# A change to a kernel

A Trainium2 kernel in raw Bass. Each change is traced through the code before it is run; then its result is given, and at the end why.

## The inputs

From the reference program:

~~~python
kernel_name = 'mk_flamingo_gated_d2_seqx_r4_6d6212'
~~~

The reference program's inputs, by name, type and shape:

~~~text
x: float32 [32, 100, 256]
ctx_1024: float32 [32, 361, 256]
g_xattn: float32 [2]
g_ffn: float32 [2]
L0_xattn_Wq: float32 [256, 256]
L0_xattn_bq: float32 [256]
L0_xattn_Wk: float32 [256, 256]
L0_xattn_bk: float32 [256]
L0_xattn_Wv: float32 [256, 256]
L0_xattn_bv: float32 [256]
L0_xattn_Wo: float32 [256, 256]
L0_xattn_bo: float32 [256]
L0_ffn_gru_w_ih: float32 [3072, 256]
L0_ffn_gru_w_hh: float32 [3072, 1024]
L0_ffn_expr_w: float32 [1024, 256]
L0_ffn_ctx_w: float32 [1024, 256]
L0_ffn_ctx_b: float32 [1024]
L0_ffn_gate_w: float32 [8, 512, 256]
L0_ffn_up_w: float32 [8, 512, 256]
L0_ffn_down_w: float32 [8, 256, 512]
L0_ffn_shared_gate_w: float32 [512, 256]
L0_ffn_shared_up_w: float32 [512, 256]
L0_ffn_shared_down_w: float32 [256, 512]
L1_ffn_router_w: float32 [256, 8]
L1_ffn_w1: float32 [8, 256, 1024]
L1_ffn_b1: float32 [8, 1024]
L1_ffn_w2: float32 [8, 1024, 256]
L1_ffn_b2: float32 [8, 256]
~~~

## The kernel

This version passes the check below. Parts that the changes do not touch are left out, as marked.

~~~python
from contextlib import ExitStack
import concourse.bass as bass
from concourse import mybir
F32 = mybir.dt.float32
BF16 = mybir.dt.bfloat16
I32 = mybir.dt.int32
U32 = mybir.dt.uint32
ALU = mybir.AluOpType
ACT = mybir.ActivationFunctionType
AX = mybir.AxisListType
P = 128
B, S, DIM = 32, 100, 256
KV, KC = 361, 121
KVP = 3 * KC
KLAST = KV - 2 * KC
KT = DIM // P
# ... lines 17 to 19 left out
class Chain:
    def __init__(self, engine, semaphore, start=0):
        self.engine, self.semaphore, self.value = engine, semaphore, start
    def step(self, instruction):
        self.value = self.value + 1
        instruction.then_inc(self.semaphore, 1)
        self.engine.wait_ge(self.semaphore, self.value)
def repeat(engine, count, turn_of):
# ... lines 28 to 33 stand in the diff
        stats = ctx.enter_context(nc.sbuf_tensor(f"stats_{stage}", [S, GROUP, 6], F32))
        mean_var = ctx.enter_context(nc.sbuf_tensor(f"mean_var_{stage}", [S, GROUP, 2], F32))
        stats_done = ctx.enter_context(nc.semaphore(f"stats_done_{stage}"))
        aggregated = ctx.enter_context(nc.semaphore(f"aggregated_{stage}"))
        taken = ctx.enter_context(nc.semaphore(f"taken_{stage}"))
        root_ready = ctx.enter_context(nc.semaphore(f"root_ready_{stage}"))
# ... lines 40 to 61 left out
def normalize(nc, out, rows, mean, rstd, b):
    return nc.vector.tensor_scalar(out, rows, mean[:, bass.ds(b, 1)], rstd[:, bass.ds(b, 1)], ALU.subtract, ALU.mult)
def load_rows(nc, stage, rows, source):
    with ExitStack() as ctx:
        rows_in = ctx.enter_context(nc.semaphore(f"rows_in_{stage}"))
        block = ctx.enter_context(nc.Block())
        @block.sync
        def _(sp):
            for n in range(4):
                some = slice(n * B // 4, (n + 1) * B // 4)
# ... lines 72 to 125 stand in the diff
        block = ctx.enter_context(nc.Block())
        @block.gpsimd
        def _(pool):
            nc.gpsimd.memset(ident[:, :], 0.0).then_inc(filled, 1)
            nc.gpsimd.memset(neg_ident[:, :], 0.0).then_inc(filled, 1)
# ... lines 131 to 137 left out
def pipelined(engine, count, turn_of):
    turn_of(0, 0, True, False)
    with engine.Fori(1, count // 2) as i:
# ... lines 141 to 143 left out
def attention(nc, rows, mean, rstd, ctxT, wqT, wkT, bqk, wvT, bv, woT, bo, g_xattn, x1, ident, neg_ident,
              whh, whhT, whh_in, to_clear, cleared_rows):
    with ExitStack() as ctx:
        def sb(name, shape, dt=F32):
            return ctx.enter_context(nc.sbuf_tensor("att_" + name, shape, dt))
        def ps(name):
            return ctx.enter_context(nc.psum_tensor("att_" + name, [P, 512], F32))
        def sem(name):
            return ctx.enter_context(nc.semaphore("att_" + name))
# ... lines 153 to 161 left out
        c_in = [sb(f"c_in{u}", [P, KT, KVP]) for u in range(2)]
        xn = sb("xn", [S, DIM])
# ... lines 164 to 183 left out
        gate_ready, cleared, bias_ready = sem("gate_ready"), sem("cleared"), sem("bias_ready")
        xn_ready, bias_added = sem("xn_ready"), sem("bias_added")
# ... lines 186 to 200 left out
        def _(sp):
# ... lines 202 to 205 left out
            def turn_of(i):
                for u in range(2):
                    b = 2 * i + u
                    if not isinstance(i, int):
                        sp.wait_ge(v_ready, 3 * b - 3)
                    sp.dma_start(c_in[u][:], ctxT[bass.ds(b, 1)].rearrange("a p k n -> (a p) k n")).then_inc(ctx_arrived[u], 16)
            repeat(sp, B // 2, turn_of)
        @block.gpsimd
        def _(pool):
            nc.gpsimd.memset(v[:], 0.0).then_inc(cleared, 1)
            nc.gpsimd.memset(neg_max[:], 0.0).then_inc(cleared, 1)
            nc.gpsimd.memset(zero_rows[:], 0.0).then_inc(cleared, 1)
            pool.wait_ge(cleared, 3)
            nc.gpsimd.memset(v[:, :, :, HD:HD + 1], 1.0).then_inc(cleared, 1)
# ... lines 220 to 225 left out
            def store(b):
                pool.wait_ge(x1_ready, b + 1)
                pool.dma_start(x1[bass.ds(b, 1)].rearrange("a s d -> (a s) d"), rows_of(b)).then_inc(stored, 16)
            def turn_of(b, u, first, last):
                pool.wait_ge(xn_ready, b + 1)
                nc.gpsimd.tensor_tensor(rows_of(b), rows_of(b), bo_gated[0:S, :], ALU.add).then_inc(bias_added, 1)
                if not first:
                    store(b - 1)
# ... lines 234 to 238 left out
        def _(act):
# ... lines 240 to 243 left out
            def xnT_out(b):
                act.wait_ge(xnT_psum, b + 1)
                nc.scalar.copy(xnT[:].rearrange("p k s -> p (k s)"), misc[:, 0:KT * S]).then_inc(xnT_ready, 1)
            def finish_before(b):
                act.wait_ge(o_psum, b + 1)
                nc.scalar.copy(att[:].rearrange("p c s -> p (c s)"), outs[:, 0:HG * S]).then_inc(att_ready, 1)
                act.wait_ge(attnT_psum, b + 1)
                nc.scalar.copy(attnT[:].rearrange("p k s -> p (k s)"), misc[:, 0:KT * S]).then_inc(attnT_ready, 1)
# ... lines 252 to 256 left out
            def turn_of(b, u, first, last):
                if not first:
                    finish_before(b - 1)
                if not last:
                    xnT_out(b + 1)
                    keys_out(b + 1, 1 - u, 0)
                for c in range(HG):
                    for pair in range(2):
                        act.wait_ge(t_psum, PAIRS * b + 2 * c + pair + 1)
                        nc.scalar.activation(probs[c % 2][:, 2 * pair:2 * pair + 2, :], score[pair][0:KC, :, 0:3 * S],
                                             ACT.Exp, scale=HD ** -0.5).then_inc(p_ready, 1)
                    if c + 1 < HG and not last:
                        keys_out(b + 1, 1 - u, c + 1)
# ... lines 270 to 458 left out
EXPERTS, RD = 8, 128
# ... lines 460 to 466 left out
def gru(nc, whh, whh_in, wihT, hT, wcT, ctx_b, weT, states, stat, ident):
    with ExitStack() as ctx:
        def sb(name, shape, dt=F32):
            return ctx.enter_context(nc.sbuf_tensor("gru_" + name, shape, dt))
        def ps(name):
            return ctx.enter_context(nc.psum_tensor("gru_" + name, [P, 512], F32))
        def sem(name):
            return ctx.enter_context(nc.semaphore("gru_" + name))
# ... lines 475 to 488 left out
        ps_rz, ps_n, ps_x = ps("ps_rz"), ps("ps_n"), ps("ps_x")
# ... lines 490 to 495 left out
        turned, stateT_ready = sem("state_turned"), [sem("stateT0_ready"), sem("stateT1_ready")]
# ... lines 497 to 540 left out
            def turn_of(it):
                for j in range(STEPS):
                    u = (j + 1) % 2
                    sp.wait_ge(h_ready, STEPS * it + j + 2)
                    sp.dma_start(states[bass.ds(it, 1), j].rearrange("a b (q n) -> (a q) b n", q=4), h[u][:]).then_inc(stored[u], 16)
                for u in range(2):
                    sp.wait_ge(stored[u], 16 * 2 * it + 32)
                sp.wait_ge(prod_ready, 4 * it)
                sp.dma_start(routed[:].rearrange("p e d -> p (e d)"),
                             states[bass.ds(it, 1)].rearrange("a j b n -> (a j b) n")).then_inc(routed_in, 16)
# ... lines 551 to 569 left out
            def turn_of(i):
                for u in range(2):
                    it = 2 * i + u
                    pool.wait_ge(gates_ready, 2 * STEPS * it)
                    pool.wait_ge(e_done, STEPS * it)
                    take_inputs(it + 1, 1 - u)
                    products(it)
# ... lines 577 to 668 left out
            def turn_of(i):
                for u in range(2):
                    steps(2 * i + u, u)
# ... lines 672 to 684 left out
        def sb(name, shape, dt=F32):
            return ctx.enter_context(nc.sbuf_tensor("route_" + name, shape, dt))
        def sem(name):
            return ctx.enter_context(nc.semaphore("route_" + name))
# ... lines 689 to 843 left out
def expert_tiles(nc, moe_in, moe_out, gu, dn, tile_expert, shared_in, experts_in, ident, slot, h_all, h_in):
    with ExitStack() as ctx:
        def sb(name, shape, dt=F32):
            return ctx.enter_context(nc.sbuf_tensor("moe_" + name, shape, dt))
        def ps(name):
            return ctx.enter_context(nc.psum_tensor("moe_" + name, [P, 512], F32))
        def sem(name):
            return ctx.enter_context(nc.semaphore("moe_" + name))
        xs = [sb(f"xs{u}", [P, DIM]) for u in range(2)]
        xT = [sb(f"xT{u}", [P, KT, P]) for u in range(2)]
# ... lines 854 to 857 left out
        ps_x, ps_m, ps_y = ps("ps_x"), ps("ps_m"), ps("ps_y")
# ... lines 859 to 861 left out
        xs_in, x_turned, xT_ready = [sem("xs_in0"), sem("xs_in1")], sem("x_turned"), sem("xT_ready")
        g_done, u_done, act_ready, mid_ready = sem("g_done"), sem("u_done"), sem("act_ready"), sem("mid_ready")
        m_turned, midT_ready, y_done, y_ready = sem("m_turned"), sem("midT_ready"), sem("y_done"), sem("y_ready")
        y_stored = [sem("y_stored0"), sem("y_stored1")]
        block = ctx.enter_context(nc.Block())
        LAST = MOE_TILES - 1
# ... lines 868 to 877 left out
            def turn_of(n, u):
                sp.wait_ge(x_turned, n + 1)
                load(n + 2, u)
                store(n - 1, 1 - u)
# ... lines 882 to 928 left out
            def turn_of(n, u):
                act.wait_ge(mid_ready, n - 1)
                gate_of(n, u)
                take_y(n - 1, 1 - u, False)
                take_x(n + 1, 1 - u)
# ... lines 934 to 949 left out
            def turn_of(n, u, first, last):
                if not first:
                    take_mid(n - 1)
                product(n, u)
# ... lines 954 to 956 left out
        def _(pe):
            def expert_of(n):
                return nc.tensor.value_load(tile_expert[0:1, bass.ds(n, 1)], min_val=0, max_val=EXPERTS)
            def turn_x(n, u, count):
                pe.wait_ge(xs_in[u], count)
                pe.wait_ge(xT_ready, n)
# ... lines 963 to 983 left out
            def turn_of(n, u, e_before, e, first=False, last=False):
                pe.wait_ge(xT_ready, n + 1)
# ... lines 986 to 991 left out
                if not first:
                    if not isinstance(n, int) or n > 1:
                        pe.wait_ge(y_ready, n - 1)
# ... lines 995 to 997 left out
            def two_tiles(i):
                before, here, after = expert_of(2 * i - 2), expert_of(2 * i - 1), expert_of(2 * i)
# ... lines 1000 to 1010 left out
            before, here = expert_of(LAST - 1), expert_of(LAST)
            turn_of(LAST, 1, before, here, last=True)
            turn_mid(LAST, 1)
            pe.wait_ge(y_ready, LAST)
            down(LAST, here)
def combine(nc, moe_out, x1, weight, slot, gate, x2):
    with ExitStack() as ctx:
        def sb(name, shape, dt=F32):
            return ctx.enter_context(nc.sbuf_tensor("mix_" + name, shape, dt))
        def sem(name):
            return ctx.enter_context(nc.semaphore("mix_" + name))
# ... lines 1022 to 1075 left out
BANDS = 4
BAND = -(-KV // BANDS)
LAST_BAND = KV - (BANDS - 1) * BAND
DSTEPS = S + BANDS - 1
FAR = 1.0e30
# ... lines 1081 to 1170 stand in the diff
                    pe.wait_ge(ctx_in[u], 16 * i + 16)
# ... lines 1172 to 1178 stand in the diff
            return ctx.enter_context(nc.sbuf_tensor("align_" + name, shape, dt))
        def sem(name):
            return ctx.enter_context(nc.semaphore("align_" + name))
        cost = sb("cost", [P, DSTEPS + 2, BAND + 1])
        least = sb("least", [P, BAND])
        back = sb("back", [P, 2, DSTEPS + 1, BAND + 1], BF16)
        up = sb("up", [P, DSTEPS + 1, BAND + 1], BF16)
        path_words = (DSTEPS + 1) * (BAND + 1)
        path = table[:].rearrange("p s n -> p (s n)").bitcast(BF16)[:, 0:path_words].rearrange("p (s n) -> p s n", n=BAND + 1)
        moved = sb("moved", [P, 2, BAND + 1], BF16)
        entry = sb("entry", [P, BAND], BF16)
        ident16 = sb("ident16", [P, P], BF16)
        ps_p = [ctx.enter_context(nc.psum_tensor(f"ps_p{u}", [P, 512], BF16)) for u in range(2)]
        set_up, own, edge = sem("a_set_up"), sem("align_own"), sem("align_edge")
        path_ready, path_turned, path_kept = sem("path_ready"), sem("path_turned"), sem("path_kept")
        block = ctx.enter_context(nc.Block())
        @block.gpsimd
        def _(pool):
            nc.gpsimd.memset(cost[:, 0:1, :], FAR).then_inc(set_up, 1)
            nc.gpsimd.memset(cost[:, 1:, 0:1], FAR).then_inc(set_up, 1)
# ... lines 1199 to 1206 left out
        def _(dve):
# ... lines 1208 to 1210 left out
            def forward(s):
                dve.wait_ge(edge, EDGE * s)
                here, after = cost[:, bass.ds(s, 1), :], cost[:, bass.ds(s + 1, 1), :]
                v.tensor_tensor(least[:].unsqueeze(1), here[:, :, 0:BAND], here[:, :, 1:BAND + 1], ALU.min).then_inc(own, 1)
# ... lines 1215 to 1219 left out
                for r in range(1, BANDS):
                    v.tensor_copy(cost[band(r), bass.ds(s + 2, 1), 0:1], after[band(r - 1), :, BAND:BAND + 1]).then_inc(edge, 1)
            for s in range(DSTEPS):
                forward(s)
            dve.wait_ge(edge, EDGE * DSTEPS)
            chain = Chain(dve, own, OWN * DSTEPS)
            before, at = cost[:, 0:DSTEPS, :], cost[:, 1:DSTEPS + 1, :]
# ... lines 1227 to 1239 left out
            own_before = OWN * DSTEPS + 8 + 2 * (BANDS - 1)
            def backward(n, more=True):
                ahead, here = path[:, bass.ds(n, 1), :], path[:, bass.ds(n + 1, 1), :]
                dve.wait_ge(edge, EDGE * (n + DSTEPS))
                v.tensor_tensor(moved[:], ahead.to_broadcast([P, 2, BAND + 1]),
                                back[:, :, bass.ds(n, 1), :].rearrange("p k a n -> p k (a n)"), ALU.mult).then_inc(own, 1)
                dve.wait_ge(own, own_before + OWN * n + 1)
                v.tensor_tensor(entry[:], moved[:, 0, 0:BAND], moved[:, 1, 1:BAND + 1], ALU.add).then_inc(own, 1)
                dve.wait_ge(own, own_before + OWN * n + 2)
                v.tensor_tensor_scan(here[:, :, 1:BAND + 1].rearrange("p a n -> p (a n)"),
                                     up[:, bass.ds(n + 1, 1), 0:BAND].rearrange("p a n -> p (a n)"), entry[:],
                                     here[:, :, 0:1].rearrange("p a n -> p (a n)"), ALU.mult, ALU.add).then_inc(path_ready, 1)
                dve.wait_ge(path_ready, n + 1)
                if more:
                    for r in range(BANDS - 1):
                        v.tensor_copy(path[band(r), bass.ds(n + 2, 1), 0:1], here[band(r + 1), :, BAND:BAND + 1]).then_inc(edge, 1)
            for n in range(DSTEPS):
                backward(n, more=n + 1 < DSTEPS)
        @block.tensor
        def _(pe):
            pe.wait_ge(set_up, 8)
            def turn_of(i):
# ... lines 1262 to 1268 stand in the diff
            pe.wait_ge(path_ready, DSTEPS)
            pe.wait_ge(path_kept, DSTEPS - 1)
            nc.tensor.transpose(ps_p[0][0:BAND, 0:P], path[:, DSTEPS, 1:BAND + 1], ident16[:, :]).then_inc(path_turned, 1)
        @block.scalar
        def _(act):
            def turn_of(i):
                for u in range(2):
                    n = 2 * i + u
                    act.wait_ge(path_turned, n + 1)
                    nc.scalar.copy(on_path[:, bass.ds(DSTEPS - 1 - n, 1), :].rearrange("p a n -> p (a n)"), ps_p[u][0:BAND, 0:P]).then_inc(path_kept, 1)
            repeat(act, DSTEPS // 2, turn_of)
            act.wait_ge(path_turned, DSTEPS)
            nc.scalar.copy(on_path[:, 0, :], ps_p[0][0:BAND, 0:P]).then_inc(path_kept, 1)
            act.wait_ge(path_kept, DSTEPS)
def add_aligned(nc, rows, ctx_rows, on_path, g_xattn, gate):
    AHEAD = 4
    with ExitStack() as ctx:
        def sb(name, shape, dt=F32):
            return ctx.enter_context(nc.sbuf_tensor("add_" + name, shape, dt))
        def sem(name):
            return ctx.enter_context(nc.semaphore("add_" + name))
        c_rows = [sb(f"e_ctx{u}", [BAND, BANDS, DIM]) for u in range(AHEAD)]
        pick = [sb(f"pick{u}", [BAND, BANDS, S]) for u in range(AHEAD)]
        ps_e = [ctx.enter_context(nc.psum_tensor(f"e_ps{u}", [P, 512], F32)) for u in range(AHEAD)]
        ctx_in = [sem(f"e_ctx_in{u}") for u in range(AHEAD)]
        gate_in, gate_ready, pick_ready, summed, added = sem("e_gate_in"), sem("e_gate_ready"), sem("pick_ready"), sem("e_summed"), sem("e_added")
        block = ctx.enter_context(nc.Block())
        @block.sync
        def _(sp):
            sp.dma_start(gate[:, :], g_xattn.partition_broadcast(P)).then_inc(gate_in, 16)
            def turn_of(i):
                for u in range(AHEAD):
                    b = AHEAD * i + u
                    if not isinstance(i, int):
                        sp.wait_ge(summed, b - AHEAD + 1)
                    sp.dma_start(c_rows[u][:], ctx_rows[bass.ds(b, 1)].rearrange("a n r d -> (a n) r d")).then_inc(ctx_in[u], 16)
            repeat(sp, B // AHEAD, turn_of)
        @block.scalar
        def _(act):
            act.wait_ge(gate_in, 16)
            nc.scalar.activation(gate[:, :], gate[:, :], ACT.Tanh).then_inc(gate_ready, 1)
            def turn_of(i):
                for u in range(AHEAD):
                    b = AHEAD * i + u
                    if not isinstance(i, int):
                        act.wait_ge(summed, b - AHEAD + 1)
                    for r in range(BANDS):
                        nc.scalar.copy(pick[u][:, r, :], on_path[:, r:r + S, bass.ds(B * r + b, 1)].rearrange("p s a -> p (s a)")).then_inc(pick_ready, 1)
            repeat(act, B // AHEAD, turn_of)
        @block.tensor
        def _(pe):
            def turn_of(i):
                for u in range(AHEAD):
                    b = AHEAD * i + u
                    pe.wait_ge(pick_ready, BANDS * b + BANDS)
                    pe.wait_ge(ctx_in[u], 16 * i + 16)
                    if not isinstance(i, int):
                        pe.wait_ge(added, b - AHEAD + 1)
                    for r in range(BANDS):
                        last = nc.tensor.matmul(ps_e[u][0:S, 0:DIM], pick[u][:, r, :], c_rows[u][:, r, :],
                                                start=(r == 0), stop=(r == BANDS - 1))
                    last.then_inc(summed, 1)
            repeat(pe, B // AHEAD, turn_of)
        @block.vector
        def _(dve):
            dve.wait_ge(gate_ready, 1)
            def turn_of(i):
                for u in range(AHEAD):
                    b = AHEAD * i + u
                    dve.wait_ge(summed, b + 1)
                    x_b = rows[:, bass.ds(b, 1), :].rearrange("p a n -> p (a n)")
                    nc.vector.scalar_tensor_tensor(x_b, ps_e[u][0:S, 0:DIM], gate[0:S, 1:2], x_b, ALU.mult, ALU.add).then_inc(added, 1)
            repeat(dve, B // AHEAD, turn_of)
            dve.wait_ge(added, B)
F2 = 1024
F2C = F2 // P
# ... lines 1345 to 1359 stand in the diff
        best = sb("r_best", [S, B])
        index = sb("r_index", [S, B])
        total = sb("r_total", [S, EXPERTS, B])
        upto = sb("r_upto", [S, EXPERTS, B])
        zeros = sb("r_zeros", [S, B])
        place = sb("r_place", [S, B])
        inside = sb("r_inside", [S, B])
# ... lines 1367 to 1378 stand in the diff
        def _(sp):
            sp.dma_start(wr[:], router).then_inc(router_in, 16)
            sp.wait_ge(router_in, 16)
        @block.gpsimd
        def _(pool):
            nc.gpsimd.iota(token_i[:], pattern=[[S, B]], base=TOKENS, channel_multiplier=1).then_inc(filled, 1)
            nc.gpsimd.memset(zeros[:], 0.0).then_inc(filled, 1)
            pool.wait_ge(filled, 2)
            nc.gpsimd.tensor_copy(token[:], token_i[:]).then_inc(filled, 1)
        @block.tensor
# ... lines 1389 to 1407 stand in the diff
            nc.tensor.matmul(ps_total[0:S, 0:B * EXPERTS], ones[0:S, 0:S], flat, start=True, stop=True).then_inc(ranked, 1)
# ... lines 1409 to 1421 stand in the diff
        @block.vector
        def _(dve):
# ... lines 1424 to 1438 stand in the diff
            v.tensor_tensor(logit[:], logit[:], every(best), ALU.subtract).then_inc(exp_in, 1)
            dve.wait_ge(exp_out, 1)
            chain.step(v.tensor_reduce(inside[:], logit[:], AX.X, ALU.add))
            chain.step(v.reciprocal(keep_gate[:], inside[:]))
            chain.step(v.tensor_scalar(keep_gate[:], keep_gate[:], gate[0:S, 1:2], None, ALU.mult))
            chain.step(v.tensor_reduce(best[:], logit[:], AX.X, ALU.max))
            chain.step(v.tensor_tensor(work[:], logit[:], every(best), ALU.is_lt))
# ... lines 1446 to 1468 left out
def dispatch(nc, xn_all, slot_put, buffer):
    with ExitStack() as ctx:
        put = ctx.enter_context(nc.semaphore("dispatched"))
# ... lines 1472 to 1478 left out
def capacity_experts(nc, buffer, result, w1, b1, w2, b2, ident):
    with ExitStack() as ctx:
        def sb(name, shape, dt=F32):
            return ctx.enter_context(nc.sbuf_tensor("cap_" + name, shape, dt))
        def ps(name):
            return ctx.enter_context(nc.psum_tensor("cap_" + name, [P, 512], F32))
        def sem(name):
            return ctx.enter_context(nc.semaphore("cap_" + name))
# ... lines 1487 to 1490 left out
        x = [sb(f"f_x{u}", [S, CT, DIM]) for u in range(2)]
        xT = sb("f_xT", [P, KT, CAPACITY])
        mid = sb("f_mid", [P, F2C, CAPACITY])
        y = [sb(f"f_y{u}", [S, CT, DIM]) for u in range(2)]
        ps_x = [ps(f"f_ps_x{u}") for u in range(KT)]
# ... lines 1496 to 1499 left out
        turned, xT_ready, m_done, mid_ready, y_done, y_ready = (sem("f_turned"), sem("f_xT_ready"), sem("f_m_done"),
                                                               sem("f_mid_ready"), sem("f_y_done"), sem("f_y_ready"))
        block = ctx.enter_context(nc.Block())
        def one(dram, e):
            return dram[bass.ds(e, 1)]
        @block.sync
        def _(sp):
            sp.dma_start(b1_sb[:], b1).then_inc(bias_in, 16)
# ... lines 1508 to 1514 stand in the diff
                    sp.dma_start(b2_sb[u][:], one(b2, e).rearrange("a n -> (a n)").partition_broadcast(S)).then_inc(loaded[u], 16)
            repeat(sp, EXPERTS // 2, turn_of)
            sp.wait_ge(bias_in, 16)
        @block.gpsimd
        def _(pool):
            def turn_of(i):
                for u in range(2):
                    e = 2 * i + u
                    pool.wait_ge(y_ready, CT * e + CT)
                    pool.dma_start(result[bass.ds(e * CAPACITY, CAPACITY), :].rearrange("(c s) d -> s c d", s=S), y[u][:]).then_inc(stored[u], 16)
            repeat(pool, EXPERTS // 2, turn_of)
# ... lines 1526 to 1528 left out
        def _(pe):
            def turn_of(i):
                for u in range(2):
                    e = 2 * i + u
                    pe.wait_ge(loaded[u], 64 * i + 64)
                    pe.wait_ge(xT_ready, KT * e)
                    for k in range(KT):
                        for c in range(CT):
                            last = nc.tensor.transpose(ps_x[k][:, c * S:(c + 1) * S], x[u][:, c, k * P:(k + 1) * P], ident[0:S, 0:S])
                        last.then_inc(turned, 1)
                    pe.wait_ge(xT_ready, KT * e + KT)
# ... lines 1540 to 1550 left out
                    for c in range(CT):
                        if c >= 2:
                            pe.wait_ge(y_ready, CT * e + c - 1)
                        else:
                            pe.wait_ge(y_ready, CT * e)
# ... lines 1556 to 1561 left out
        def _(act):
            act.wait_ge(bias_in, 16)
            def turn_of(i):
                for u in range(2):
                    e = 2 * i + u
                    act.wait_ge(y_done, CT * e)
                    for f in range(F2C):
                        act.wait_ge(m_done, F2C * e + f + 1)
                        nc.scalar.activation(mid[:, f, :], ps_m[f % 2][:, 0:CAPACITY], ACT.Relu,
                                             bias=b1_sb[:, bass.ds(e, 1), f:f + 1].rearrange("p a n -> p (a n)")).then_inc(mid_ready, 1)
            repeat(act, EXPERTS // 2, turn_of)
        @block.vector
        def _(dve):
            def turn_of(i):
                for u in range(2):
                    e = 2 * i + u
                    dve.wait_ge(m_done, F2C * e)
                    for k in range(KT):
                        dve.wait_ge(turned, KT * e + k + 1)
                        nc.vector.tensor_copy(xT[:, k, :], ps_x[k][:, 0:CAPACITY]).then_inc(xT_ready, 1)
                    dve.wait_ge(stored[u], 16 * i)
                    dve.wait_ge(loaded[u], 64 * i + 64)
                    for c in range(CT):
                        dve.wait_ge(y_done, CT * e + c + 1)
                        nc.vector.tensor_tensor(y[u][:, c, :], ps_y[c % 2][0:S, 0:DIM], b2_sb[u][:], ALU.add).then_inc(y_ready, 1)
            repeat(dve, EXPERTS // 2, turn_of)
def finish(nc, rows, result, slot_get, keep_gate, out):
    with ExitStack() as ctx:
        N = 8
        got = [ctx.enter_context(nc.sbuf_tensor(f"got{u}", [S, DIM], F32)) for u in range(N)]
        got_in = [ctx.enter_context(nc.semaphore(f"got_in{u}")) for u in range(N)]
        out_ready = ctx.enter_context(nc.semaphore("out_ready"))
        out_stored = ctx.enter_context(nc.semaphore("out_stored"))
# ... lines 1595 to 1609 left out
        def _(sp):
            def turn_of(b):
                sp.wait_ge(out_ready, b + 1)
                sp.dma_start(out[bass.ds(b, 1)].rearrange("a s d -> (a s) d"),
                             rows[:, bass.ds(b, 1), :].rearrange("p a n -> p (a n)")).then_inc(out_stored, 16)
            repeat(sp, B, turn_of)
            sp.wait_ge(out_stored, 16 * B)
def constants_for_routing(nc, below, iota_e, iota_s):
    with ExitStack() as ctx:
        counted_e = ctx.enter_context(nc.sbuf_tensor("counted_e", [P, TILES, EXPERTS], I32))
        counted_s = ctx.enter_context(nc.sbuf_tensor("counted_s", [S, B, EXPERTS], I32))
        counted = ctx.enter_context(nc.semaphore("counted"))
# ... lines 1622 to 1633 left out
def clear_semaphores(nc):
    numbers = sorted(nc.released_uncleared_semaphores)
    starts = [n for n in numbers if n - 1 not in numbers]
    with nc.Block() as block:
        @block.gpsimd
        def _(pool):
            for first in starts:
# ... lines 1641 to 1646 stand in the diff
    def dram(name, shape):
        return nc.dram_tensor(name, shape, F32, kind="Internal").ap()
    x1 = dram("x1", (B, S, DIM))
    x2 = dram("x2", (B, S, DIM))
# ... lines 1651 to 1660 left out
    with ExitStack() as ctx:
        def sb(stack, name, shape, dt=F32, **more):
            return stack.enter_context(nc.sbuf_tensor(name, shape, dt, **more))
# ... lines 1664 to 1671 left out
        whh_in = ctx.enter_context(nc.semaphore("whh_in"))
        cleared_rows = ctx.enter_context(nc.semaphore("cleared_rows"))
        shared_in = ctx.enter_context(nc.semaphore("shared_in"))
        experts_in = ctx.enter_context(nc.semaphore("experts_in"))
        h_in = ctx.enter_context(nc.semaphore("h_in"))
# ... lines 1677 to 1711 left out
        with ExitStack() as alignment:
            on_path = sb(alignment, "on_path", [BAND, DSTEPS, P], BF16)
            with ExitStack() as tables:
                table = sb(tables, "table", [P, DSTEPS, BAND])
# ... lines 1716 to 1728 left out
def layouts(i):
# ... lines 1730 to 1737 left out
    ctxT = np.zeros((B, P, KT, KVP), i["ctx_1024"].dtype)
# ... lines 1739 to 1778 left out
~~~

## The check

Each version is built for the chip and then run in the instruction-level simulator with its race detector on. The run must end, and the outputs must be finite and agree with the reference within bounds. A version can fail by a data race, a semaphore race, a deadlock, NaN or inf, wrong values, a read of memory that it has not written, or a refusal by the build. The simulator fills memory that was never written with NaN and refuses most reads of bytes that still belong to an earlier tile.

## Change 1, to the kernel above

~~~diff
--- before.py
+++ after.py
@@ -28,6 +28,9 @@
     turn_of(0)
     with engine.Fori(1, count) as i:
         turn_of(i)
+def reused(engine, semaphore, i, u, of, per=1):
+    if not isinstance(i, int):
+        engine.wait_ge(semaphore, per * (of * (i - 1) + u + 1))
 def row_statistics(nc, stage, rows, mean, rstd):
     with ExitStack() as ctx:
         GROUP = 8
@@ -72,54 +75,55 @@
                 sp.dma_start(rows[:, some, :], source[some].rearrange("b s d -> s b d")).then_inc(rows_in, 16)
             sp.wait_ge(rows_in, 4 * 16)
 def normalized_rows_out(nc, rows, mean, rstd, h_rows, hT, ident):
+    AT_ONCE = 4
     with ExitStack() as ctx:
-        h = [ctx.enter_context(nc.sbuf_tensor(f"h{u}", [S, DIM], F32)) for u in range(2)]
-        turned = [ctx.enter_context(nc.psum_tensor(f"turned{u}", [P, 512], F32)) for u in range(2)]
+        h = [ctx.enter_context(nc.sbuf_tensor(f"h{u}", [S, DIM], F32)) for u in range(AT_ONCE)]
+        turned = [ctx.enter_context(nc.psum_tensor(f"turned{u}", [P, 512], F32)) for u in range(AT_ONCE)]
         h_ready = ctx.enter_context(nc.semaphore("h_ready"))
-        h_stored = [ctx.enter_context(nc.semaphore(f"h_stored{u}")) for u in range(2)]
+        h_stored = [ctx.enter_context(nc.semaphore(f"h_stored{u}")) for u in range(AT_ONCE)]
         h_turned = ctx.enter_context(nc.semaphore("h_turned"))
         hT_ready = ctx.enter_context(nc.semaphore("hT_ready"))
         block = ctx.enter_context(nc.Block())
         @block.vector
         def _(dve):
             def turn_of(i):
-                for u in range(2):
-                    b = 2 * i + u
+                for u in range(AT_ONCE):
+                    b = AT_ONCE * i + u
                     dve.wait_ge(h_stored[u], 16 * i)
-                    dve.wait_ge(h_turned, 2 * i)
+                    reused(dve, h_turned, i, u, AT_ONCE)
                     normalize(nc, h[u][:], rows[:, bass.ds(b, 1), :].rearrange("p a n -> p (a n)"), mean, rstd, b).then_inc(h_ready, 1)
-            repeat(dve, B // 2, turn_of)
+            repeat(dve, B // AT_ONCE, turn_of)
         @block.tensor
         def _(pe):
             def turn_of(i):
-                for u in range(2):
-                    b = 2 * i + u
+                for u in range(AT_ONCE):
+                    b = AT_ONCE * i + u
                     pe.wait_ge(h_ready, b + 1)
-                    pe.wait_ge(hT_ready, 2 * i)
+                    reused(pe, hT_ready, i, u, AT_ONCE)
                     for k in range(KT):
                         last = nc.tensor.transpose(turned[u][:, k * S:(k + 1) * S], h[u][:, k * P:(k + 1) * P], ident[0:S, 0:S])
                     last.then_inc(h_turned, 1)
-            repeat(pe, B // 2, turn_of)
+            repeat(pe, B // AT_ONCE, turn_of)
         @block.scalar
         def _(act):
             def turn_of(i):
-                for u in range(2):
-                    b = 2 * i + u
+                for u in range(AT_ONCE):
+                    b = AT_ONCE * i + u
                     act.wait_ge(h_turned, b + 1)
                     nc.scalar.copy(hT[:, :, bass.ds(b, 1), :].rearrange("p k a s -> p k (a s)"),
                                    turned[u][:, 0:KT * S].rearrange("p (k s) -> p k s", k=KT)).then_inc(hT_ready, 1)
-            repeat(act, B // 2, turn_of)
+            repeat(act, B // AT_ONCE, turn_of)
             act.wait_ge(hT_ready, B)
         @block.sync
         def _(sp):
             def turn_of(i):
-                for u in range(2):
-                    b = 2 * i + u
+                for u in range(AT_ONCE):
+                    b = AT_ONCE * i + u
                     sp.wait_ge(h_ready, b + 1)
                     sp.dma_start(h_rows[bass.ds(b, 1)].rearrange("a s d -> (a s) d"), h[u][:]).then_inc(h_stored[u], 16)
-            repeat(sp, B // 2, turn_of)
-            for u in range(2):
-                sp.wait_ge(h_stored[u], 16 * (B // 2))
+            repeat(sp, B // AT_ONCE, turn_of)
+            for u in range(AT_ONCE):
+                sp.wait_ge(h_stored[u], 16 * (B // AT_ONCE))
 def constants(nc, ident, neg_ident, one_row):
     with ExitStack() as ctx:
         filled = ctx.enter_context(nc.semaphore("const_filled"))
@@ -1081,90 +1085,106 @@
 def band(r):
     return slice(B * r, B * r + B)
 def distances(nc, rows, mean, rstd, ctxT, table, ones, ident):
+    AT_ONCE = 4
     with ExitStack() as ctx:
         def sb(name, shape, dt=F32):
             return ctx.enter_context(nc.sbuf_tensor("dist_" + name, shape, dt))
         def sem(name):
             return ctx.enter_context(nc.semaphore("dist_" + name))
-        c_in = [sb(f"d_ctx{u}", [P, KT, KVP]) for u in range(2)]
-        square = [sb(f"d_square{u}", [P, KT, KV]) for u in range(2)]
-        xn = [sb(f"d_xn{u}", [S, DIM]) for u in range(2)]
-        xx = [sb(f"d_xx{u}", [S, DIM]) for u in range(2)]
-        norm = [sb(f"d_norm{u}", [S, 1]) for u in range(2)]
-        xT = [sb(f"d_xT{u}", [P, KT, S]) for u in range(2)]
-        dist = [sb(f"d_dist{u}", [S, KV]) for u in range(2)]
-        ps_x = [ctx.enter_context(nc.psum_tensor(f"d_ps_x{u}", [P, 512], F32)) for u in range(2)]
-        ps_d = [ctx.enter_context(nc.psum_tensor(f"d_ps_d{u}", [P, 512], F32)) for u in range(2)]
-        ctx_in = [sem("d_ctx_in0"), sem("d_ctx_in1")]
+        c_in = [sb(f"d_ctx{u}", [P, KT, KVP]) for u in range(AT_ONCE)]
+        square = [sb(f"d_square{u}", [P, KT, KV]) for u in range(AT_ONCE)]
+        xn = [sb(f"d_xn{u}", [S, DIM]) for u in range(AT_ONCE)]
+        xx = [sb(f"d_xx{u}", [S, DIM]) for u in range(AT_ONCE)]
+        norm = [sb(f"d_norm{u}", [S, 1]) for u in range(AT_ONCE)]
+        xT = [sb(f"d_xT{u}", [P, KT, S]) for u in range(AT_ONCE)]
+        dist = [sb(f"d_dist{u}", [S, KV]) for u in range(AT_ONCE)]
+        ps_x = [ctx.enter_context(nc.psum_tensor(f"d_ps_x{u}", [P, 512], F32)) for u in range(AT_ONCE)]
+        ps_d = [ctx.enter_context(nc.psum_tensor(f"d_ps_d{u}", [P, 512], F32)) for u in range(AT_ONCE)]
+        ctx_in = [sem(f"d_ctx_in{u}") for u in range(AT_ONCE)]
         squared, xn_ready, turned, xT_ready = sem("d_squared"), sem("d_xn_ready"), sem("d_turned"), sem("d_xT_ready")
         norm_ready, summed, square_ready, dist_ready = sem("d_norm_ready"), sem("d_summed"), sem("d_square_ready"), sem("d_dist_ready")
-        placed = [sem("d_placed0"), sem("d_placed1")]
+        placed = [sem(f"d_placed{u}") for u in range(AT_ONCE)]
         cleared = sem("d_cleared")
         block = ctx.enter_context(nc.Block())
         @block.sync
         def _(sp):
-            sp.wait_ge(cleared, 1)
-            for b in range(B + 2):
+            for b in range(B + AT_ONCE):
+                before = b - AT_ONCE
+                u = b % AT_ONCE
                 if b < B:
-                    if b >= 2:
-                        sp.wait_ge(summed, b - 1)
-                        sp.wait_ge(squared, b - 1)
-                    sp.dma_start(c_in[b % 2][:], ctxT[b]).then_inc(ctx_in[b % 2], 16)
-                if b >= 2:
-                    sp.wait_ge(dist_ready, b - 1)
+                    if before >= 0:
+                        sp.wait_ge(summed, before + 1)
+                        sp.wait_ge(squared, before + 1)
+                    sp.dma_start(c_in[u][:], ctxT[b]).then_inc(ctx_in[u], 16)
+                if before >= 0:
+                    if before == 0:
+                        sp.wait_ge(cleared, 3)
+                    sp.wait_ge(dist_ready, before + 1)
                     for r in range(BANDS):
                         n = BAND if r < BANDS - 1 else LAST_BAND
-                        sp.dma_start(table[B * r + b - 2:B * r + b - 1, r:r + S, 0:n],
-                                     dist[b % 2][:, r * BAND:r * BAND + n]).then_inc(placed[b % 2], 16)
-            for u in range(2):
-                sp.wait_ge(placed[u], 16 * BANDS * (B // 2))
+                        sp.dma_start(table[B * r + before:B * r + before + 1, r:r + S, 0:n],
+                                     dist[u][:, r * BAND:r * BAND + n]).then_inc(placed[u], 16)
+            for u in range(AT_ONCE):
+                sp.wait_ge(placed[u], 16 * BANDS * (B // AT_ONCE))
         @block.gpsimd
         def _(pool):
-            nc.gpsimd.memset(table[:], FAR).then_inc(cleared, 1)
-            def turn_of(i):
-                for u in range(2):
+            def turn_of(i):
+                for u in range(AT_ONCE):
                     pool.wait_ge(ctx_in[u], 16 * i + 16)
-                    pool.wait_ge(summed, 2 * i)
+                    reused(pool, summed, i, u, AT_ONCE)
                     nc.gpsimd.tensor_tensor(square[u][:], c_in[u][:, :, 0:KV], c_in[u][:, :, 0:KV], ALU.mult).then_inc(squared, 1)
-            repeat(pool, B // 2, turn_of)
+            turn_of(0)
+            nc.gpsimd.memset(table[:, 0:BANDS - 1, :], FAR).then_inc(cleared, 1)
+            nc.gpsimd.memset(table[:, S:DSTEPS, :], FAR).then_inc(cleared, 1)
+            nc.gpsimd.memset(table[:, BANDS - 1:S, LAST_BAND:BAND], FAR).then_inc(cleared, 1)
+            with pool.Fori(1, B // AT_ONCE) as i:
+                turn_of(i)
         @block.vector
         def _(dve):
             def turn_of(i):
-                for u in range(2):
-                    b = 2 * i + u
-                    dve.wait_ge(turned, 2 * i)
-                    dve.wait_ge(norm_ready, 2 * i)
+                for u in range(AT_ONCE):
+                    b = AT_ONCE * i + u
+                    reused(dve, turned, i, u, AT_ONCE)
+                    reused(dve, norm_ready, i, u, AT_ONCE)
                     normalize(nc, xn[u][:], rows[:, bass.ds(b, 1), :].rearrange("p a n -> p (a n)"), mean, rstd, b).then_inc(xn_ready, 1)
+                for u in range(AT_ONCE):
+                    b = AT_ONCE * i + u
                     dve.wait_ge(turned, b + 1)
                     nc.vector.tensor_scalar(xT[u][:].rearrange("p k s -> p (k s)"), ps_x[u][:, 0:KT * S], -2.0, None, ALU.mult).then_inc(xT_ready, 1)
+                for u in range(AT_ONCE):
+                    b = AT_ONCE * i + u
                     dve.wait_ge(summed, b + 1)
                     dve.wait_ge(norm_ready, b + 1)
                     dve.wait_ge(placed[u], 16 * BANDS * i)
                     nc.vector.tensor_scalar(dist[u][:], ps_d[u][0:S, 0:KV], norm[u][:, 0:1], 0.0, ALU.add, ALU.max).then_inc(square_ready, 1)
-            repeat(dve, B // 2, turn_of)
+            repeat(dve, B // AT_ONCE, turn_of)
         @block.scalar
         def _(act):
             def turn_of(i):
-                for u in range(2):
-                    b = 2 * i + u
+                for u in range(AT_ONCE):
+                    b = AT_ONCE * i + u
                     act.wait_ge(xn_ready, b + 1)
-                    act.wait_ge(square_ready, 2 * i)
+                    reused(act, square_ready, i, u, AT_ONCE)
                     nc.scalar.activation(xx[u][:], xn[u][:], ACT.Square, accum_out=norm[u][:, 0:1]).then_inc(norm_ready, 1)
+                for u in range(AT_ONCE):
+                    b = AT_ONCE * i + u
                     act.wait_ge(square_ready, b + 1)
                     nc.scalar.activation(dist[u][:], dist[u][:], ACT.Sqrt).then_inc(dist_ready, 1)
-            repeat(act, B // 2, turn_of)
+            repeat(act, B // AT_ONCE, turn_of)
         @block.tensor
         def _(pe):
             def turn_of(i):
-                for u in range(2):
-                    b = 2 * i + u
+                for u in range(AT_ONCE):
+                    b = AT_ONCE * i + u
                     pe.wait_ge(xn_ready, b + 1)
-                    pe.wait_ge(xT_ready, 2 * i)
+                    reused(pe, xT_ready, i, u, AT_ONCE)
                     for k in range(KT):
                         last = nc.tensor.transpose(ps_x[u][:, k * S:(k + 1) * S], xn[u][:, k * P:(k + 1) * P], ident[0:S, 0:S])
                     last.then_inc(turned, 1)
+                for u in range(AT_ONCE):
+                    b = AT_ONCE * i + u
                     pe.wait_ge(squared, b + 1)
-                    pe.wait_ge(square_ready, 2 * i)
+                    reused(pe, square_ready, i, u, AT_ONCE)
                     for k in range(KT):
                         nc.tensor.matmul(ps_d[u][0:S, 0:KV], ones[:, 0:S], square[u][:, k, :], start=(k == 0), stop=False)
                     pe.wait_ge(xT_ready, b + 1)
@@ -1172,7 +1192,7 @@
                     for k in range(KT):
                         last = nc.tensor.matmul(ps_d[u][0:S, 0:KV], xT[u][:, k, :], c_in[u][:, k, 0:KV], start=False, stop=(k == KT - 1))
                     last.then_inc(summed, 1)
-            repeat(pe, B // 2, turn_of)
+            repeat(pe, B // AT_ONCE, turn_of)
 def align(nc, table, on_path, ident):
     with ExitStack() as ctx:
         def sb(name, shape, dt=F32):
@@ -1262,7 +1282,7 @@
                 for u in range(2):
                     n = 2 * i + u
                     pe.wait_ge(path_ready, n + 1)
-                    pe.wait_ge(path_kept, 2 * i)
+                    reused(pe, path_kept, i, u, 2)
                     nc.tensor.matmul(ps_p[u][0:BAND, 0:P], path[:, bass.ds(n + 1, 1), 1:BAND + 1].rearrange("p a n -> p (a n)"),
                                      ident16[:, :], is_transpose=True, start=True, stop=True).then_inc(path_turned, 1)
             repeat(pe, DSTEPS // 2, turn_of)
@@ -1345,15 +1365,16 @@
 CAPACITY = TOKENS // EXPERTS
 CT = CAPACITY // S
 def route_once(nc, rows, mean, rstd, router, below, ones, ident, iota_s, xn_all, slot_put, slot_get, keep_gate, gate):
+    AT_ONCE = 4
     with ExitStack() as ctx:
         def sb(name, shape, dt=F32):
             return ctx.enter_context(nc.sbuf_tensor("once_" + name, shape, dt))
         def sem(name):
             return ctx.enter_context(nc.semaphore("once_" + name))
-        x_now = [sb(f"r_x{u}", [S, DIM]) for u in range(2)]
+        x_now = [sb(f"r_x{u}", [S, DIM]) for u in range(AT_ONCE)]
         kept = sem("r_kept")
         wr = sb("wr", [P, KT, EXPERTS])
-        xT = [sb(f"r_xT{u}", [P, KT, S]) for u in range(2)]
+        xT = [sb(f"r_xT{u}", [P, KT, S]) for u in range(AT_ONCE)]
         logit = sb("logit", [S, B, EXPERTS])
         work = sb("r_work", [S, B, EXPERTS])
         hot = sb("r_hot", [S, B, EXPERTS])
@@ -1367,12 +1388,12 @@
         beyond = sb("r_beyond", [S, B])
         token_i = sb("token_i", [S, B], I32)
         token = sb("token", [S, B])
-        ps_x = [ctx.enter_context(nc.psum_tensor(f"r_ps_x{u}", [P, 512], F32)) for u in range(2)]
-        ps_l = [ctx.enter_context(nc.psum_tensor(f"r_ps_l{u}", [P, 512], F32)) for u in range(2)]
+        ps_x = [ctx.enter_context(nc.psum_tensor(f"r_ps_x{u}", [P, 512], F32)) for u in range(AT_ONCE)]
+        ps_l = ctx.enter_context(nc.psum_tensor("r_ps_l", [P, 512], F32))
         ps_rank = ctx.enter_context(nc.psum_tensor("r_ps_rank", [P, 512], F32))
         ps_total = ctx.enter_context(nc.psum_tensor("r_ps_total", [P, 512], F32))
         router_in, filled = sem("router_in"), sem("r_filled")
-        xn_ready, turned, xT_ready, scored, logit_ready = sem("r_xn_ready"), sem("r_turned"), sem("r_xT_ready"), sem("scored"), sem("logit_ready")
+        xn_ready, turned, xT_ready, scored = sem("r_xn_ready"), sem("r_turned"), sem("r_xT_ready"), sem("scored")
         exp_in, exp_out, hot_ready, ranked, own = sem("r_exp_in"), sem("r_exp_out"), sem("r_hot_ready"), sem("r_ranked"), sem("r_own")
         block = ctx.enter_context(nc.Block())
         @block.sync
@@ -1389,19 +1410,20 @@
         def _(pe):
             pe.wait_ge(router_in, 16)
             def turn_of(i):
-                for u in range(2):
-                    b = 2 * i + u
+                for u in range(AT_ONCE):
+                    b = AT_ONCE * i + u
                     pe.wait_ge(xn_ready, b + 1)
-                    pe.wait_ge(xT_ready, 2 * i)
+                    reused(pe, xT_ready, i, u, AT_ONCE)
                     for k in range(KT):
                         last = nc.tensor.transpose(ps_x[u][:, k * S:(k + 1) * S], x_now[u][:, k * P:(k + 1) * P], ident[0:S, 0:S])
                     last.then_inc(turned, 1)
+                for u in range(AT_ONCE):
+                    b = AT_ONCE * i + u
                     pe.wait_ge(xT_ready, b + 1)
-                    pe.wait_ge(logit_ready, 2 * i)
                     for k in range(KT):
-                        last = nc.tensor.matmul(ps_l[u][0:S, 0:EXPERTS], xT[u][:, k, :], wr[:, k, :], start=(k == 0), stop=(k == KT - 1))
+                        last = nc.tensor.matmul(ps_l[0:S, bass.ds(EXPERTS * b, EXPERTS)], xT[u][:, k, :], wr[:, k, :], start=(k == 0), stop=(k == KT - 1))
                     last.then_inc(scored, 1)
-            repeat(pe, B // 2, turn_of)
+            repeat(pe, B // AT_ONCE, turn_of)
             pe.wait_ge(hot_ready, 1)
             flat = hot[:].rearrange("p b e -> p (b e)")
             nc.tensor.matmul(ps_rank[0:S, 0:B * EXPERTS], below[0:S, 0:S], flat, start=True, stop=True).then_inc(ranked, 1)
@@ -1409,13 +1431,13 @@
         @block.scalar
         def _(act):
             def turn_of(i):
-                for u in range(2):
-                    b = 2 * i + u
-                    act.wait_ge(xn_ready, b + 1)
+                for u in range(AT_ONCE):
+                    b = AT_ONCE * i + u
+                    act.wait_ge(turned, b + 1)
+                    reused(act, scored, i, u, AT_ONCE)
+                    nc.scalar.copy(xT[u][:].rearrange("p k s -> p (k s)"), ps_x[u][:, 0:KT * S]).then_inc(xT_ready, 1)
                     nc.scalar.copy(xn_all[:, bass.ds(b, 1), :].rearrange("p a n -> p (a n)"), x_now[u][:]).then_inc(kept, 1)
-                    act.wait_ge(turned, b + 1)
-                    nc.scalar.copy(xT[u][:].rearrange("p k s -> p (k s)"), ps_x[u][:, 0:KT * S]).then_inc(xT_ready, 1)
-            repeat(act, B // 2, turn_of)
+            repeat(act, B // AT_ONCE, turn_of)
             act.wait_ge(exp_in, 1)
             nc.scalar.activation(logit[:], logit[:], ACT.Exp).then_inc(exp_out, 1)
             act.wait_ge(kept, B)
@@ -1424,15 +1446,14 @@
             v = nc.vector
             chain = Chain(dve, own)
             def turn_of(i):
-                for u in range(2):
-                    b = 2 * i + u
-                    dve.wait_ge(turned, 2 * i)
-                    dve.wait_ge(kept, 2 * i)
+                for u in range(AT_ONCE):
+                    b = AT_ONCE * i + u
+                    reused(dve, turned, i, u, AT_ONCE)
+                    reused(dve, kept, i, u, AT_ONCE)
                     normalize(nc, x_now[u][:], rows[:, bass.ds(b, 1), :].rearrange("p a n -> p (a n)"), mean, rstd, b).then_inc(xn_ready, 1)
-                    dve.wait_ge(scored, b + 1)
-                    v.tensor_copy(logit[:, bass.ds(b, 1), :].rearrange("p a n -> p (a n)"), ps_l[u][0:S, 0:EXPERTS]).then_inc(logit_ready, 1)
-            repeat(dve, B // 2, turn_of)
-            dve.wait_ge(logit_ready, B)
+            repeat(dve, B // AT_ONCE, turn_of)
+            dve.wait_ge(scored, B)
+            chain.step(v.tensor_copy(logit[:], ps_l[0:S, 0:B * EXPERTS].rearrange("p (b e) -> p b e", e=EXPERTS)))
             def every(a):
                 return a[:].unsqueeze(2).to_broadcast([S, B, EXPERTS])
             chain.step(v.tensor_reduce(best[:], logit[:], AX.X, ALU.max))
@@ -1508,7 +1529,7 @@
             def turn_of(i):
                 for u in range(2):
                     e = 2 * i + u
-                    sp.wait_ge(y_ready, CT * 2 * i)
+                    reused(sp, y_ready, i, u, 2, per=CT)
                     sp.dma_start(x[u][:], buffer[bass.ds(e * CAPACITY, CAPACITY), :].rearrange("(c s) d -> s c d", s=S)).then_inc(loaded[u], 16)
                     sp.dma_start(w1_sb[u][:], one(w1, e).rearrange("a p k n -> (a p) k n")).then_inc(loaded[u], 16)
                     sp.dma_start(w2_sb[u][:], one(w2, e).rearrange("a p k n -> (a p) k n")).then_inc(loaded[u], 16)
@@ -1641,6 +1662,7 @@
                 stop = first
                 while stop in numbers:
                     stop += 1
+                pool.dma_reset(range(first, stop))
                 pool.sem_clear(range(first, stop))
 def build(nc, x, ctx_rows, ctxT, wqT, wkT, bqk, wvT, bv, woT, bo, g_xattn, g_ffn, whhT, wihT, wcT, ctx_b, weT, guT, dnT,
           router, w1, b1, w2, b2, out):
~~~

### Trace

1. The diff, hunk by hunk:
 - `reused` is a new helper: it waits for `per * (of * (i - 1) + u + 1)`, and does nothing for an integer trip.
 - `normalized_rows_out`: `h`, `turned`, `h_stored` go from 2 to 4; waits move to `reused`.
 - `distances`: all buffers, `ps_x`, `ps_d`, `ctx_in`, `placed` go from 2 to 4; DVE, PE and ACT work in phases of four; one table memset becomes three, placed after `turn_of(0)`.
 - `align`: the `path_kept` wait becomes per buffer.
 - `route_once`: four `x_now`, `xT`, `ps_x`; one `ps_l` bank for all logits; `logit_ready` is gone; ACT's copies are reordered.
 - `capacity_experts`: the load wait becomes per buffer.
 - `clear_semaphores`: `pool.dma_reset` before `pool.sem_clear`.

2. `reused` numbers. With of=4, i=1, u=0 the wait is for 1, so use b=0 has finished before b=4. With i=7, u=3 it is 28, so use 27 has finished before b=31. The peeled trip has fresh buffers. B=32 gives 8 trips, an exact division.

3. `normalized_rows_out`. DVE overwrites `h[u]` after `h_stored[u]` reaches 16*i and `h_turned` reaches b-3. PE overwrites `turned[u]` after `hT_ready` reaches b-3, and ACT reads it after `h_turned` b+1. The next store on `h_stored[u]` needs `h_ready`, which follows DVE's own wait, so no foreign increment fills it. The final wait is 16*8 = 128. Four full-bank tensors give PE and ACT different banks unless u matches, and then they are ordered.

4. PSUM space in `distances`: four `ps_x` plus four `ps_d`, each 512 fp32, or 2 KiB per partition. That is exactly 8 banks, the whole of PSUM. Does another tensor stay live? Every printed PSUM allocation sits in a function's own ExitStack, and the printed outer allocations are SBUF. `route_once` uses 4+1+1+1 = 7.

5. SBUF in `distances`: one set is 2904+2888+1024+1024+4+800+1444 = 10088 bytes, so four take 40352. `align`, run with the same `table` and `on_path`, holds about 97 KB of its own (`cost` 38640, `back` 38272, `up` 19136 and small ones). The new peak therefore stays below one that already fits. The other functions grow by 2 to 4 KB.

6. The table's fill. BAND=91, LAST_BAND=88, DSTEPS=103. Are all bytes written? Band r receives rows r..r+99. The memsets cover rows 0..2, rows 100..102, and columns 88..90 of rows 3..99. Band 0 has rows 0..99 by DMA and 100..102 by memset. Band 1 has row 0 by memset, 1..100 by DMA and 101..102 by memset. Band 3 has rows 0..2 by memset, 3..102 by DMA in columns 0..87; columns 88..90 come from the third memset, or the second in rows 100..102. Nothing is missing, and no FAR cell is lost.

7. Overlap of memsets and DMAs: band 0 of rows 0..2 is written by both. SP runs `sp.wait_ge(cleared, 3)` at before=0, ahead of every table DMA. Three increments from one queue make 3 mean all. The order holds.

8. Does the late fill hang SP? At b=4 SP needs `summed` 1, `squared` 1, `cleared` 3, `dist_ready` 1. Pool's `turn_of(0)` needs only loads 0..3, which SP issues with no waits; the memsets follow it. Nothing circular.

9. A middle trip, i=3. SP at b=12 waits for `summed` 9 and `squared` 9, loads `c_in[0]`, then waits for `dist_ready` 9 and stores batch 8. Both readers of `c_in[0]`, Pool and PE, are covered, and both passed their `ctx_in[0]` waits earlier. DVE in trip 3 writes `dist[0]` after `placed[0]` reaches 192, which is batches 0, 4, 8; batch 8's store depends only on trip 2's DVE and ACT. No cycle. The last: b=32..35 stores batches 28..31, and `placed` ends at 64*8 = 512.

10. The phases. DVE runs normalise×4, `xT`×4, `dist`×4; PE transposes×4, products×4; ACT squares×4, roots×4. Normalise needs the previous trip's `turned` and `norm_ready`. `xT[u]` is overwritten after DVE waited for the previous `summed` at that u. `norm[u]` and `xx[u]` are rewritten after `square_ready` b-3, by when DVE has read the norm, itself behind `norm_ready`. `ps_d[u]` restarts after the same count; `square[u]` after `summed` b-3. Each accumulation completes in its own bank before the next u begins. All ordered.

11. `align`: PE at n=2i+u waits for `path_kept` 2i+u-1, the copy of n-2. May PE now write `ps_p[0]` while ACT reads `ps_p[1]`? Yes, and if two 1 KiB tensors shared a bank this would collide. The preceding code already let PE write `ps_p[1]`, after `path_ready` alone, while ACT could read `ps_p[0]`; that ran clean under the detector, which supports separate banks. The tail, `path_kept` 102, is unchanged.

12. `route_once`, the shared `ps_l`. Columns 8b..8b+7 for b=0..31 fill 256 fp32, half a bank. Does a later `start` spoil earlier logits? The Trainium skill's PSUM page states that `first_mm` clears bits over the bank, not data. Each batch issues k=0 then k=1 with no other `start` to that bank between, and PE keeps matmul order, so finished logits remain. DVE reads only after `scored` 32, so no collision, and all columns read are written. The dynamic column offset is a start address only, on a 4-byte dtype.

13. ACT there: it waits for `turned` b+1 and `scored` b-3, writes `xT[u]`, then copies `x_now[u]`. The dropped `xn_ready` wait is implied, since PE waited for it before incrementing `turned`. DVE reuses `x_now[u]` after `turned` and `kept` b-3. ACT's trip 1 needs `scored` 1, which PE gives in trip 0 after ACT's four trip-0 copies. `logit` is written through `chain.step`, which waits before the reduce. Uses of `logit_ready` in unseen lines cannot be judged.

14. `capacity_experts`: CAPACITY=400, CT=4. For e=2 the wait is 4, for e=3 it is 8, for e=7 it is 24. Expert e-2's last `y_ready` follows its down product and DVE's read of `b2_sb[u]`; PE's and DVE's `loaded[u]` waits precede it. The loads touch only set u.

15. `pool.dma_reset(range(first, stop))` stands before the clear on the same queue, over released semaphores. The functions drain their DMAs in the printed lines. The Trainium skill does not say what this call does; nothing printed makes it wrong.

16. Forecast: no fault was found. The riskiest new access is the per-batch `start` matmul into one `ps_l` bank, closed by the single read after `dve.wait_ge(scored, B)` and by groups issued one after another. The table fill comes next, closed by `sp.wait_ge(cleared, 3)`. Residual doubt lies in `dma_reset` and in full PSUM use. The version should pass.

Verdict before the run: it passes the check (chance of passing: 87 in 100).

### Result

The version passed the check.

## Why change 1 passed

A near version failed with a semaphore race:

~~~text
SemaphoreRace: Pool (I-11185) drains, which waits for semaphore $115 got_in6 to reach 576, the software DGE's count for the DMAs it queued on it, but the semaphore is at 64 after being decremented or cleared without a dma_reset: on hardware Pool is still waiting (dma_reset the semaphore before clearing it).
~~~

From that version to this one:

~~~diff
--- before.py
+++ after.py
@@ -1663,4 +1663,5 @@
                 while stop in numbers:
                     stop += 1
+                pool.dma_reset(range(first, stop))
                 pool.sem_clear(range(first, stop))
 def build(nc, x, ctx_rows, ctxT, wqT, wkT, bqk, wvT, bv, woT, bo, g_xattn, g_ffn, whhT, wihT, wcT, ctx_b, weT, guT, dnT,
~~~

The place most easily broken is the recycling of semaphore numbers that Pool DMAs have used. `pool.dma_reset(range(first, stop))`, added directly before `pool.sem_clear(range(first, stop))`, keeps it right.

The near version differs by that line alone and fails as a semaphore race. Its message supplies the rule: the software DGE keeps its own count for the DMAs queued on a semaphore, and clearing the semaphore without a reset leaves that count standing. Pool's drain then wants `got_in6` at 576 while it holds 64.

The numbers fit a recycled number. In `finish`, N = 8 semaphores likely share 32 gathers, four each, hence 64; the gathers are left out. The other 512 equals 32 DMAs of 16, likely queued by Pool on $115 under an earlier name. Which name is not shown.

The kernel before the change passed with a bare `sem_clear`. Likely its numbers fell so that no drain met a stale count; this change adds and drops semaphores, which moves the numbers. The call sites of `clear_semaphores` are left out.

The larger risks in the data path also hold: SP's `sp.wait_ge(cleared, 3)` precedes every table DMA, and the single `ps_l` bank is read only after `dve.wait_ge(scored, B)`.

The message says hardware Pool would still be waiting. No chip run is shown.

The trace in hindsight. The outcome was right, but the deciding line was only brushed: step 15 noted `dma_reset` without saying what it prevents, and step 16 named the `ps_l` bank as riskiest. Steps 6, 7 and 12 soundly close the table fill and the shared bank.

Step 9 is too narrow in "depends only on trip 2's DVE and ACT": batch 8's `dist_ready` also needs PE's `summed` 9, and SP waits for Pool's `squared` 9 first. All of these belong to trip 2, so its conclusion stands.

Step 13 is false in "after ACT's four trip-0 copies": `scored` 1 needs `xT_ready` 1, one copy.

Step 15 is false in "drain their DMAs in the printed lines": no closing wait is printed for Pool's stores in `attention` or `capacity_experts`, and `dispatch` is left out; that drain was a guess.

The result settles, for the simulator, the doubts about `dma_reset` and all eight PSUM banks in use.

To carry over. When a change adds or drops semaphores in a kernel that clears and recycles their numbers, check that any number used by Pool-issued DMAs gets `dma_reset` before `sem_clear`; clearing a semaphore does not reset the software DGE's count, by the message.
